# A change to a kernel

A Trainium2 kernel in raw Bass. Each change is traced through the code before it is run; then its result is given, and at the end why.

## The inputs

From the reference program:

~~~python
kernel_name = 'mk_adj_ffn_d1_adj_r2_e019e5'
_drawn_inputs = setup_inputs
def setup_inputs(seed: int=0):
    np.random.seed(seed)
    _w = jnp.asarray
    def _rec_inputs():
        import jax
        import jax.numpy as jnp
        _gk = jax.random.key(seed)
        x = -0.0005207 + 1.001 * jax.random.normal(jax.random.fold_in(_gk, 1), (8192, 128), jnp.float32)
        _a = jax.random.bernoulli(jax.random.fold_in(_gk, 2), 0.000488281, (8192, 8192))
        _a = jnp.logical_or(_a, jnp.swapaxes(_a, -1, -2))
        _a = jnp.logical_or(_a, jnp.eye(8192, dtype=bool))
        _af = _a.astype(jnp.float32)
        _af = _af * jax.random.uniform(jax.random.fold_in(_gk, 3), (8192, 8192), jnp.float32, 0.05, 1)
        adj = _af
        return (x, adj)
    x, adj = _rec_inputs()
    def _L0_gnn_setup():
        import jax, jax.numpy as jnp
        import numpy as np
        N = 4096
        F_IN = 128
        F_OUT = 128
        key = jax.random.key(seed)
        k1, k2, k3 = jax.random.split(key, 3)
        H = jax.random.normal(k1, (N, F_IN), dtype=jnp.float32)
        A_tilde = jax.random.uniform(k2, (N, N), dtype=jnp.float32)
        limit = np.sqrt(6.0 / (F_IN + F_OUT)).astype(np.float32)
        W = jax.random.uniform(k3, (F_IN, F_OUT), dtype=jnp.float32, minval=-limit, maxval=limit)
        return {'H': H, 'A_tilde': A_tilde, 'W': W}
    _L0_gnn_all = _L0_gnn_setup()
    _L0_gnn_in = {k: v for k, v in _L0_gnn_all.items() if k in ('W',)}
    del _L0_gnn_all
    def _L0_ffn_setup():
        import jax, jax.numpy as jnp
        import numpy as np
        B, K, D = (256, 16, 128)
        E = 32
        H = int(D * 0.25)
        key = jax.random.key(seed)
        ks = jax.random.split(key, 7)
        d_rs = D ** (-0.5)
        h_rs = H ** (-0.5)
        x = jax.random.normal(ks[0], (B, K, D), dtype=jnp.float32)
        router_w = jax.random.uniform(ks[1], (E, D), jnp.float32, -d_rs, d_rs)
        router_b = jax.random.uniform(ks[2], (E,), jnp.float32, -d_rs, d_rs)
        W1 = jax.random.uniform(ks[3], (E, D, H), jnp.float32, -h_rs, h_rs)
        b1 = jax.random.uniform(ks[4], (E, H), jnp.float32, -h_rs, h_rs)
        W2 = jax.random.uniform(ks[5], (E, H, D), jnp.float32, -d_rs, d_rs)
        b2 = jax.random.uniform(ks[6], (E, D), jnp.float32, -d_rs, d_rs)
        return {'x': x, 'router_w': router_w, 'router_b': router_b, 'W1': W1, 'b1': b1, 'W2': W2, 'b2': b2}
    _L0_ffn_all = _L0_ffn_setup()
    _L0_ffn_in = {k: v for k, v in _L0_ffn_all.items() if k in ('router_w', 'router_b', 'W1', 'b1', 'W2', 'b2')}
    del _L0_ffn_all
    return {'x': x, 'adj': adj, 'L0_gnn_W': _L0_gnn_in['W'], 'L0_ffn_router_w': _L0_ffn_in['router_w'], 'L0_ffn_router_b': _L0_ffn_in['router_b'], 'L0_ffn_W1': _L0_ffn_in['W1'], 'L0_ffn_b1': _L0_ffn_in['b1'], 'L0_ffn_W2': _L0_ffn_in['W2'], 'L0_ffn_b2': _L0_ffn_in['b2']}
def setup_inputs(seed=0):
    import zlib
    import numpy as np
    out = dict(_drawn_inputs(seed))
    spreads = {}
    factors = {'L0_ffn_b1': 4.286}
    for name, (base, spread) in spreads.items():
        noise = np.random.default_rng([zlib.crc32(name.encode()), seed]).standard_normal(out[name].shape)
        drawn = base * np.exp(spread * noise) if base else spread * noise
        out[name] = jnp.asarray(drawn.astype(out[name].dtype))
    for name, factor in factors.items():
        out[name] = (out[name] * factor).astype(out[name].dtype)
    return out
~~~

## The kernel

This version passes the check below. Parts that the changes do not touch are left out, as marked.

~~~python
from contextlib import ExitStack
import concourse.bass as bass
from concourse import mybir
def gnn_ffn_kernel(nc, x, adj, adj_t, pack, gnn_w, router_w, router_b, w1, b1, w2, b2, out):
    F32, BF16, U32, I32 = mybir.dt.float32, mybir.dt.bfloat16, mybir.dt.uint32, mybir.dt.int32
    ALU, ACT, AX = mybir.AluOpType, mybir.ActivationFunctionType, mybir.AxisListType
    N, D = x.shape
    E, _, HID = w1.shape
    P = 128
    SQ = 32
    A = B = P // SQ
    G = A * B
    ROWS = G * SQ
    STRIPS = N // ROWS
    TQ = 4
    QS = STRIPS // TQ
    HB = B // 2
# ... lines 18 to 21 left out
    EC = P // HID
    SLICES = E // EC
    EPS = 1e-5
    RAW = 3
    SLOTS = 21
# ... lines 27 to 38 stand in the diff
    order2 = [s for s in reversed(range(STRIPS)) if not kept(s, STRIPS - 1)]
    def pieces_of(n):
# ... lines 41 to 58 left out
    place = {p: i for i, (p, _) in enumerate(phase1)}
# ... lines 60 to 71 left out
    before, n = {}, 0
# ... lines 73 to 95 left out
    ffn = [s for s in range(STRIPS) if s not in order2] + order2
    ready = [done_2[s] - 1 - N1 if s in order2 else 0 for s in ffn]
    end = len(phase2) - 1
    QUARTERS = 4
    steps_at = {}
    def step(i, *what):
        steps_at.setdefault(i, []).append(what)
    at = -8
    for n in range(NR):
        at = max(ready[n], at + 8)
        step(at, "message", n)
# ... lines 107 to 117 stand in the diff
        step(at + 7, "choose", n)
# ... lines 119 to 130 stand in the diff
    step(at + 5, "route", m)
    step(at + 7, "choose", m)
# ... lines 133 to 148 stand in the diff
            return ctx.enter_context(nc.sbuf_tensor(name, shape, dt))
        def sem(name):
            return ctx.enter_context(nc.semaphore(name))
        raw = sb("raw", [P, RAW, HG, CW])
        turned = sb("turned", [P, SLOTS, HB, ROWS])
        g = sb("g", [P, STRIPS, B, D])
        prod = sb("prod", [P, STRIPS, ROWS])
# ... lines 156 to 158 left out
        ident = sb("ident", [P, P])
# ... lines 160 to 166 left out
        b1_t = sb("b1_t", [P, SLICES])
        b2_sum = sb("b2_sum", [3 * E, D], BF16)
        xs = sb("xs", [P, 2, B, D])
        stats = sb("stats", [P, B, 6])
        mv = sb("mv", [P, B, 2])
        rstd = sb("rstd", [P, 2, B])
# ... lines 173 to 178 stand in the diff
        w2_sb = spare(1, 0, SLICES * D).rearrange("p (c d) -> p c d", c=SLICES)
# ... lines 180 to 189 stand in the diff
        b2_part = spare(6, B * D + 2 * D, 3 * D // 2).bitcast(BF16)[0:3 * E, :]\
            .rearrange("p (k d) -> p k d", k=3)
        which = spare(7, 0, B * P)
        count = spare(7, B * P, B * E).rearrange("p (b e) -> p b e", b=B)
        ident_b = spare(7, B * P + B * E, P // 2).bitcast(BF16)
        number = spare(7, B * P + B * E + P // 2, P // 2).bitcast(BF16)[0:E, :]
# ... lines 196 to 198 left out
        def slot(p):
            kind, k, _ = slot_of[p]
# ... lines 201 to 209 left out
        raw_flat = raw[:, :, :, :].rearrange("p k g c -> p (k g c)")
        cut = [0]
        def room(size):
# ... lines 213 to 227 stand in the diff
            cut2[0] += size
# ... lines 229 to 248 stand in the diff
        po = banks[6]
        pm = banks[7]
        rt, rz, ro = banks[2], banks[3], banks[4]
# ... lines 252 to 286 left out
        f_relu = sem("f_relu")
# ... lines 288 to 301 stand in the diff
        r_t = sem("r_t")
        r_z = sem("r_z")
        r_hid = sem("r_hid")
# ... lines 305 to 313 stand in the diff
        @block.sync
        def _(sp):
            for n, (s, u, q) in enumerate(chunks1):
                if n >= RAW:
                    m = n - RAW
                    if pieces_of(m):
                        sp.wait_ge(piece_turned, landed[pieces_of(m)[-1]] + 1)
                    if summed_upto[m]:
                        sp.wait_ge(raw_summed, summed_upto[m])
                    sp.wait_ge(raw_by_act, act_upto[m])
                sp.dma_start(raw[:, n % RAW, :, :], adj[s, u, q]).then_inc(raw_in[n % RAW], 16)
            def load_piece(p):
                s, t, h = p
                if slot_free[p] > 0:
                    sp.wait_ge(piece_used, slot_free[p])
                sp.dma_start(slot(p), adj_t[s, t, h]).then_inc(piece_in[slot_of[p][1]], 16)
            def load_weights(k):
                if k == 0:
                    sp.wait_ge(f_tile_experts, 1)
                if k >= RING:
                    sp.wait_ge(r_o, k - RING + 1)
                _, experts_of = nc.values_load_multi_w_load_instructions(
                    tile_expert[0:1, TG * k:TG * k + TG], engines=[mybir.EngineType.SP], min_val=0, max_val=E - 1)
                for j, e in enumerate(experts_of):
# ... lines 338 to 350 stand in the diff
                if i == FIRST_GROUP + AHEAD:
# ... lines 352 to 361 stand in the diff
            pool.memset(quads[:, :, :], 0.0).then_inc(const_pool, 1)
            pool.memset(eps[:, :], EPS).then_inc(const_pool, 1)
            pool.wait_ge(const_pool, 3)
            pool.affine_select(out=ident[:, :], in_=ident[:, :], compare_op=ALU.not_equal, fill=1.0, base=0,
                               pattern=[[-1, P]], channel_multiplier=1).then_inc(const_pool, 1)
            for a in range(A):
                pool.affine_select(out=quads[:, :, :], in_=quads[:, :, :], compare_op=ALU.not_equal, fill=1.0,
                                   base=-SQ * a, pattern=[[0, A], [-1, SQ]], channel_multiplier=1)\
                    .then_inc(const_pool, 1)
                pool.wait_ge(const_pool, 5 + a)
            def load_x(k, s):
                if 2 <= k < STRIPS + 2:
                    pool.wait_ge(g_ready, 2 * (k - 1))
# ... lines 375 to 382 stand in the diff
                pool.dma_start(b2_sb[E * k:E * k + E, :], b2).then_inc(b2_in, 16)
            pool.dma_start(w1_sb, w1.rearrange("e d h -> d e h")).then_inc(experts_in, 16)
            pool.dma_start(w2_sb, w2.rearrange("(c e) h d -> (e h) c d", e=EC)).then_inc(experts_in, 16)
            pool.iota(count, pattern=[[0, B], [1, E]], base=-E, channel_multiplier=0,
                      allow_small_or_imprecise_dtypes=True).then_inc(experts_set, 1)
            pool.tensor_copy(ident_b, ident[:, :]).then_inc(experts_set, 1)
            pool.iota(which[0:E, 0:P], pattern=[[0, P]], base=0, channel_multiplier=1,
                      allow_small_or_imprecise_dtypes=True).then_inc(experts_set, 1)
            for e in range(EC):
                pool.wait_ge(experts_set, 3 + e)
                pool.iota(member[HID * e:HID * e + HID, :], pattern=[[EC, SLICES]], base=e, channel_multiplier=0,
                          allow_small_or_imprecise_dtypes=True).then_inc(experts_set, 1)
# ... lines 395 to 449 stand in the diff
            act.dma_start(rw_nat[:, :], router_w).then_inc(const_dma, 16)
            act.dma_start(b1_nat[:, :], b1.rearrange("(c e) h -> c (e h)", e=EC)).then_inc(const_dma, 16)
            act.dma_start(rb[:, :], router_b.rearrange("(o e) -> o e", o=1).broadcast_to((P, E)))\
# ... lines 453 to 461 left out
            def save(s):
                act.wait_ge(piece_used, done_1[s])
                nc.scalar.activation(prod[:, s, :], open_1[s % BANKS1][:, :], ACT.Copy).then_inc(prod_saved, 1)
# ... lines 465 to 472 left out
            for n, (s, u, q) in enumerate(chunks1):
# ... lines 474 to 489 left out
                if n == 2:
                    act.wait_ge(const_turned, 1)
                    nc.scalar.activation(rw_t[:, :], pm[:, 0:E], ACT.Copy)
                    nc.scalar.activation(b1_t[:, :], pm[:, E:E + SLICES], ACT.Copy).then_inc(const_kept, 1)
# ... lines 494 to 498 left out
                save(r)
# ... lines 500 to 507 stand in the diff
                ins.then_inc(f_msg, 1)
                norm_root_(STRIPS + n)
            def flip(n):
                act.wait_ge(f_y_turned, n + 1)
                nc.scalar.activation(y_t[n % 2], pm[:, :], ACT.Copy).then_inc(f_y_t, 1)
            def choose(n):
                act.wait_ge(f_hot_turned, n - NR + 1)
                nc.scalar.activation(hot_t[n % 2], pm[0:3 * E, :], ACT.Copy).then_inc(f_hot, 1)
            def group(k):
# ... lines 517 to 523 stand in the diff
                        w = weights[(TG * (k - 1) + j) % WEIGHTS]
# ... lines 525 to 534 stand in the diff
                    if n > NR:
                        act.wait_ge(f_hid, SLICES * (n - NR))
                    nc.scalar.activation(which, pm[:, :], ACT.Copy).then_inc(f_which, 1)
# ... lines 538 to 557 left out
        def _(dve):
            links = [0]
            def chain(ins):
                links[0] += 1
                ins.then_inc(dve_chain, 1)
                dve.wait_ge(dve_chain, links[0])
# ... lines 564 to 586 left out
            def finish_sums(s, u):
                mine = slice(HB * u, HB * u + HB)
# ... lines 589 to 591 left out
                nc.vector.tensor_tensor(g[:, s, mine, :], xs[:, s % 2, mine, :],
                                        rowscale[:, s, mine].unsqueeze(2).broadcast_to((P, HB, D)),
                                        ALU.mult).then_inc(g_ready, 1)
# ... lines 595 to 604 left out
            for n, (s, u, q) in enumerate(chunks1):
                dve.wait_ge(raw_in[n % RAW], CHUNK_IN * (n // RAW + 1))
                if act_groups[n] < HG:
                    nc.vector.tensor_reduce(part[:, s % 2, u, act_groups[n]:HG, q], raw[:, n % RAW, act_groups[n]:HG, :],
                                            AX.X, ALU.add).then_inc(raw_summed, 1)
# ... lines 610 to 618 left out
            def merge(s):
                dve.wait_ge(piece_used, done_2[s])
                dve.wait_ge(prod_saved, STRIPS)
                nc.vector.tensor_tensor(prod[:, s, :], open_2[s % BANKS2][:, :], prod[:, s, :], ALU.add)\
                    .then_inc(prod_saved, 1)
            def message(n):
                k = STRIPS + n
# ... lines 626 to 633 stand in the diff
            def route(n):
                def wide(v):
# ... lines 636 to 642 stand in the diff
                chain(nc.vector.tensor_reduce(best[:, :], logit[:, :, :], AX.X, ALU.max))
                chain(nc.vector.tensor_tensor(hit[:, :, :], logit[:, :, :], wide(best[:, :]), ALU.is_equal))
# ... lines 645 to 651 stand in the diff
                    dve.wait_ge(f_hot_turned, n - NR)
                nc.vector.tensor_tensor(onehot, count[:, :, :].unsqueeze(2).broadcast_to((P, B, 3, E)),
                                        first[:, :].unsqueeze(2).unsqueeze(3).broadcast_to((P, B, 3, E)),
# ... lines 655 to 692 stand in the diff
                    if k >= 2:
                        dve.wait_ge(r_z, k - 1)
                    nc.vector.tensor_copy(y_tile_t[k % 2], rt[:, :]).then_inc(r_t, 1)
                if k >= 2:
# ... lines 697 to 708 stand in the diff
                    k = SLICES * (n - NR) + c
                    dve.wait_ge(f_relu, k + 1)
                    nc.vector.scalar_tensor_tensor(hid[k % 3], which, member[:, c:c + 1], hid[k % 3],
                                                   ALU.is_equal, ALU.mult).then_inc(f_hid, 1)
            def emit(n):
                dve.wait_ge(f_o_part, SLICES * (n - NR + 1))
                nc.vector.scalar_tensor_tensor(x1[:, n % 2, :, :], po[:, :].rearrange("p (b f) -> p b f", b=B), 0.0,
                                               x1[:, n % 2, :, :], ALU.max, ALU.add).then_inc(f_res, 1)
            for i in range(TAIL):
# ... lines 718 to 721 left out
                for what, *n in steps_at.get(i, []):
                    if what == "message":
                        message(*n)
                    elif what == "route":
                        route(*n)
                    elif what == "experts":
                        experts(*n)
                    elif what == "emit":
# ... lines 730 to 741 stand in the diff
            pe.wait_ge(const_dma, 16 * CONST_DMAS)
            nc.tensor.transpose(pm[:, 0:E], rw_nat[:, :], ident[0:E, 0:E])
            nc.tensor.transpose(pm[:, E:E + SLICES], b1_nat[:, :], ident[0:SLICES, 0:SLICES])\
# ... lines 745 to 796 left out
            def message(n):
                s = ffn[n]
                pe.wait_ge(prod_saved, saved_2.get(s, STRIPS))
                if 1 <= n <= NR:
                    pe.wait_ge(f_ranked, n)
# ... lines 802 to 819 left out
            def choose(n):
                pe.wait_ge(f_onehot, n + 1)
                for b in range(B):
                    ins = nc.tensor.matmul(pm[0:3 * E, b * P:b * P + P], onehot[:, b, :, :], ident_b,
                                           start=True, stop=True)
# ... lines 825 to 831 stand in the diff
                                     hot[:, b, :].unsqueeze(1).broadcast_to((P, B - 1 - b, E)),
                                     start=False, stop=False, skip_group_check=True)
                for b in range(B):
# ... lines 835 to 840 stand in the diff
                if k < GROUPS:
                    pe.wait_ge(tile_in[k % TILE_RING], 16 * (k // TILE_RING + 1))
# ... lines 843 to 850 stand in the diff
                    pe.wait_ge(weights_in[k1 % RING], 16 * TG * (k1 // RING + 1))
# ... lines 852 to 854 left out
                    for j in range(TG):
                        ins = nc.tensor.matmul(rz[0:HID, P * j:P * j + P], weights_of(k1, j)[:, 0:HID],
                                               y_tile_t[k1 % 2][:, P * j:P * j + P], start=True, stop=True)
                    ins.then_inc(r_z, 1)
                if 0 <= k - 2 < GROUPS:
                    k2 = k - 2
# ... lines 861 to 867 stand in the diff
                                               weights_of(k2, j)[0:HID + 1, HID:HID + D], start=True, stop=True)
                    ins.then_inc(r_o, 1)
            def experts(n, quarter):
                def hidden(c):
# ... lines 872 to 876 left out
                    if n == STRIPS - 2 and c < 2:
                        pe.wait_ge(r_res, GROUPS)
# ... lines 879 to 881 left out
                def output(c):
                    k = SLICES * (n - NR) + c
                    if c == 0:
                        if n == NR:
                            pe.wait_ge(b2_split, 1)
                        else:
                            pe.wait_ge(f_res, n - NR)
# ... lines 889 to 910 left out
            for i in range(TAIL):
                if i < len(phase2):
                    multiply(phase2[i])
                for what, *n in steps_at.get(i, []):
# ... lines 915 to 918 left out
                    elif what == "route":
                        route(*n)
                    elif what == "choose":
                        choose(*n)
                    elif what == "experts":
# ... lines 924 to 929 stand in the diff
        "L0_ffn_b2"]
def kernel(**inputs):
# ... lines 932 to 937 left out
    first = adj.reshape(16, 4, 32, 2, 2, 4, 4, 4, 32, 4).transpose(0, 3, 5, 7, 2, 4, 1, 9, 6, 8)
# ... lines 939 to 957 left out
~~~

## The check

Each version is built for the chip and then run in the instruction-level simulator with its race detector on. The run must end, and the outputs must be finite and agree with the reference within bounds. A version can fail by a data race, a semaphore race, a deadlock, NaN or inf, wrong values, a read of memory that it has not written, or a refusal by the build. The simulator fills memory that was never written with NaN and refuses most reads of bytes that still belong to an earlier tile. The race detector takes semaphore waits and drains, with what follows from them, as order. Queue order serves between TensorE's matmuls and transposes, except in the row-tile case below; on another engine it does not order a compute instruction's write after an earlier compute instruction's read, whatever the distance. It also counts as data races, when nothing orders them, two engines on one PSUM bank and 32-partition quadrant, reads included; two matmuls from different row tiles of one tiling mode into one bank and quadrant; and two Pool instructions in which different Q7 cores both read or both write the same 16 partitions, the cores being counted from each operand's start partition. A wait on an engine's compute instruction covers its earlier compute instructions. Most reads of SBUF or PSUM bytes last written under another tensor's name are refused, padding included.

## Change 1, to the kernel above

~~~diff
--- before.py
+++ after.py
@@ -27,12 +27,14 @@
     SLOTS2 = 10
     BANKS1, BANKS2 = 6, 2
     LATE = 2
-    NR = 12
+    NR = 14
     BLOCKS = NR * B
     TILES = BLOCKS + E - 1
     TG = 4
     GROUPS = -(-TILES // TG)
     PACKED = HID + D + 1
+    WIDE = 2 * D + 1
+    NOWHERE = 1 << 20
     def kept(s, t):
         return t <= s + KEEP[s]
     chunks1 = [(s, u, q) for s in range(STRIPS) for u in range(2) for q in reversed(range(QS))]
@@ -107,11 +109,11 @@
         step(at + 4, "flip", n)
         step(at + 5, "route", n)
         step(at + 7, "rank", n)
-    step(at + 7, "place")
-    PLACED = at + 7
-    at += 15
+        step(at + 9, "mark", n)
+    PLACED = at + 9
+    FIRST_GROUP = PLACED + 9
     for n in range(NR, STRIPS - 2):
-        at = max(ready[n], at)
+        at = max(ready[n], PLACED + 1)
         step(at, "message", n)
         step(at + 4, "flip", n)
         step(at + 5, "route", n)
@@ -119,12 +121,11 @@
         for c in range(QUARTERS):
             step(at + 8, "experts", n, c)
         step(at + 9, "emit", n)
-        at += 9
-    FIRST_GROUP = at + 1
+        FIRST_GROUP = max(FIRST_GROUP, at + 10)
     for k in range(GROUPS + 2):
-        step(min(end - 1, FIRST_GROUP + k // 2), "group", k)
+        step(min(end - 1, FIRST_GROUP + k), "group", k)
     m, n = STRIPS - 2, STRIPS - 1
-    at = max(ready[m], FIRST_GROUP + GROUPS // 2 + 1)
+    at = max(ready[m], FIRST_GROUP) + 1
     assert at + 7 < end
     step(at, "message", m)
     step(at + 4, "flip", m)
@@ -133,16 +134,14 @@
     steps_at.setdefault(end, []).extend([
         ("experts", m, 0), ("message", n), ("experts", m, 1), ("flip", n), ("experts", m, 2),
         ("route", n), ("experts", m, 3), ("choose", n), ("emit", m)])
-    adds = {0: range(0, 4), 1: range(4, 7), 3: range(7, 9)}
     for c in range(QUARTERS):
-        steps_at[end] += [("experts", n, c)] + [("add", k) for k in adds.get(c, ())]
-    steps_at[end] += [("emit", n)] + [("add", k) for k in range(9, NR)]
+        steps_at[end] += [("experts", n, c)]
+    steps_at[end] += [("emit", n)]
     TAIL = end + 1
     x_v = x.rearrange("(s p b) f -> s p b f", s=STRIPS, b=B)
     out_v = out.rearrange("(s p b) f -> s p b f", s=STRIPS, b=B)
-    y_rows = nc.dram_tensor("y_rows", (GROUPS * TG * P, D), F32, kind="Internal").ap()
-    z_rows = nc.dram_tensor("z_rows", (GROUPS * TG * P, D), F32, kind="Internal").ap()
-    y_rows_v, z_rows_v = (v.rearrange("(g k p) f -> g p k f", k=TG, p=P) for v in (y_rows, z_rows))
+    sorted_rows = nc.dram_tensor("sorted_rows", (GROUPS * TG * P, WIDE), F32, kind="Internal").ap()
+    sorted_v = sorted_rows.rearrange("(g k p) f -> g p k f", k=TG, p=P)
     ctx = ExitStack()
     with ctx:
         def sb(name, shape, dt=F32):
@@ -173,6 +172,7 @@
         best = sb("best", [P, B])
         first = sb("first", [P, B])
         discard = sb("discard", [P, 2, CW], BF16)
+        no_row = sb("no_row", [P, WIDE])
         def spare(k, at, size):
             return turned[:, SLOTS - 8 + k, :, :].rearrange("p b r -> p (b r)")[:, at:at + size]
         w1_sb = spare(0, 0, E * HID).rearrange("p (e h) -> p e h", e=E)
@@ -180,10 +180,10 @@
         hid = [spare(2, 0, B * P), spare(2, B * P, B * P), spare(6, B * D, B * P)]
         x1 = spare(3, 0, 2 * B * D).rearrange("p (k b d) -> p k b d", k=2, b=B)
         def x1_of(n):
-            return prod[:, ffn[n], :].rearrange("p (b d) -> p b d", b=B) if n < NR else x1[:, n % 2, :, :]
+            return row_of(n)[:, :, D:2 * D] if n < NR else x1[:, n % 2, :, :]
         y = spare(6, 0, B * D).rearrange("p (b d) -> p b d", b=B)
         def y_of(n):
-            return y_all[n].rearrange("p (b d) -> p b d", b=B) if n < NR else y
+            return row_of(n)[:, :, 0:D] if n < NR else y
         hot_t = [spare(5, k * B * P // 2, B * P // 2).bitcast(BF16)[0:3 * E, :] for k in range(2)]
         logit, hit = (spare(4, B * P + k * B * E, B * E).rearrange("p (b e) -> p b e", b=B) for k in range(2))
         b2_sb, b2_rest = (spare(6, B * D + k * D, D)[0:3 * E, :] for k in range(2))
@@ -213,15 +213,20 @@
             cut[0] += size
             assert cut[0] <= RAW * HG * CW
             return raw_flat[:, cut[0] - size:cut[0]]
-        y_all = [room(B * D) for _ in range(NR)]
+        ROW_RING = 3
+        row = [room(B * WIDE).rearrange("p (b f) -> p b f", b=B) for _ in range(ROW_RING)]
+        def row_of(n):
+            return row[n % ROW_RING]
         hid_r = [room(TG * P) for _ in range(2)]
         RING = 7
         WEIGHTS = RING * TG
-        weights_at = cut[0]
         weights = [room(PACKED + 3)[:, 0:PACKED] for _ in range(WEIGHTS)]
-        TILE_RING, RES_RING = 4, 4
-        y_tile, res, y_tile_t = y_all[0:TILE_RING], y_all[TILE_RING:TILE_RING + RES_RING], y_all[8:10]
-        scratch = raw_flat[:, weights_at:cut[0]]
+        RES_RING = 7
+        res = [room(TG * D) for _ in range(RES_RING)]
+        TILE_RING = 5
+        prod_flat = prod[:, STRIPS - 11:STRIPS, :].rearrange("p s r -> p (s r)")
+        tile = [prod_flat[:, TG * WIDE * k:TG * WIDE * k + TG * WIDE].rearrange("p (k f) -> p k f", k=TG)
+                for k in range(TILE_RING)]
         cut2 = [SLOTS2 * HB * ROWS]
         turned_flat = turned[:, :, :, :].rearrange("p k b r -> p (k b r)")
         def room2(size):
@@ -229,20 +234,24 @@
             assert cut2[0] <= (SLOTS - 8) * HB * ROWS
             return turned_flat[:, cut2[0] - size:cut2[0]]
         y_t = [room2(B * P), spare(4, 0, B * P)]
-        onehot_all = room2(BLOCKS * E // 2).bitcast(BF16).rearrange("p (n b e) -> p n b e", n=NR, b=B)
+        y_tile_t = [room2(TG * P) for _ in range(2)]
+        onehot_r = [room2(B * E // 2).bitcast(BF16).rearrange("p (b e) -> p b e", b=B) for _ in range(2)]
         lower = room2(P // 2).bitcast(BF16)
         ones = room2(P // 2).bitcast(BF16)
-        upto = room2(E * E // 2).bitcast(BF16).rearrange("p (e f) -> p e f", e=E)
-        full = room2(BLOCKS)
-        tile_no = room2(GROUPS * TG)
-        rank_all = room2(BLOCKS)
-        chosen = room2(BLOCKS)
+        one = room2(E)
+        steps = room2(TG)
+        tile_row = room2(GROUPS * TG)
+        opens_tile = room2(B * GROUPS * TG // 2).bitcast(BF16).rearrange("p (b k) -> p b k", b=B)
+        expert_no = room2(B).bitcast(BF16)[:, 0:B]
+        rank_row = room2(B)
         pos = room2(BLOCKS).bitcast(U32)
-        run = room2(E)
-        taken, last_tile, base = room2(E), room2(E), room2(E)
-        ranks = room2(B * E).rearrange("p (b e) -> p b e", b=B)
-        tile_e = room2(GROUPS * TG)
+        run, upto = [room2(E) for _ in range(2)], [room2(E) for _ in range(2)]
+        held, behind = room2(E), room2(E)
+        over, more, base, jump, gap, start, change = (room2(E) for _ in range(7))
+        wants = room2(E * TG).rearrange("p (e k) -> p e k", e=E)
+        ranks, late = (spare(4, B * P + (2 + k) * B * E, B * E).rearrange("p (b e) -> p b e", b=B) for k in range(2))
         tile_expert = room2(GROUPS * TG).bitcast(I32)
+        out_row = room2(GROUPS * TG).bitcast(U32)
         banks = [ctx.enter_context(nc.psum_tensor(f"bank{i}", [P, 512], F32)) for i in range(8)]
         open_1, open_2 = banks[0:4] + banks[6:8], banks[0:2]
         pz = banks[4:6]
@@ -288,14 +297,17 @@
         f_hid = sem("f_hid")
         f_o_part = sem("f_o_part")
         f_res = sem("f_res")
-        stored = [sem(f"stored{i}") for i in range(2)]
+        stored = sem("stored")
         sort_set = sem("sort_set")
         zeroed = sem("zeroed")
         f_rank_made = sem("f_rank_made")
         f_ranked = sem("f_ranked")
         f_placed = sem("f_placed")
+        f_marked = sem("f_marked")
+        f_tiles_counted = sem("f_tiles_counted")
+        f_numbered = sem("f_numbered")
         f_tile_experts = sem("f_tile_experts")
-        rows_sorted = sem("rows_sorted")
+        rows_sorted = [sem(f"rows_sorted{i}") for i in range(ROW_RING)]
         weights_in = [sem(f"weights_in{i}") for i in range(RING)]
         tile_in = [sem(f"tile_in{i}") for i in range(TILE_RING)]
         r_turned = sem("r_turned")
@@ -305,9 +317,6 @@
         r_o = sem("r_o")
         r_res = sem("r_res")
         res_out = [sem(f"res_out{i}") for i in range(RES_RING)]
-        rows_back = [sem(f"rows_back{n}") for n in range(NR)]
-        f_added = sem("f_added")
-        stored_r = sem("stored_r")
         CONST_DMAS = 4
         CHUNK_IN = 16
         block = ctx.enter_context(nc.Block())
@@ -338,13 +347,14 @@
                     sp.dma_start(weights[(TG * k + j) % WEIGHTS],
                                  pack[bass.ds(e, 1)].rearrange("o p f -> (o p) f")).then_inc(weights_in[k % RING], 16)
             def load_first_tiles():
-                sp.wait_ge(rows_sorted, 16 * BLOCKS)
+                for i in range(ROW_RING):
+                    sp.wait_ge(rows_sorted[i], 16 * B * len(range(i, NR, ROW_RING)))
                 for k in range(TILE_RING):
-                    sp.dma_start(y_tile[k].rearrange("p (k f) -> p k f", k=TG), y_rows_v[k]).then_inc(tile_in[k], 16)
+                    sp.dma_start(tile[k], sorted_v[k]).then_inc(tile_in[k], 16)
             AHEAD = 6
             loads_at = {}
             for k in range(GROUPS):
-                at = PLACED + 10 + 2 * k if k < RING else FIRST_GROUP + AHEAD + (k - RING + 2) // 2
+                at = PLACED + 9 + 2 * k if k < RING else max(PLACED + 9 + 2 * RING, FIRST_GROUP + AHEAD + k - RING + 2)
                 loads_at.setdefault(min(at, end), []).append(k)
             for i, p in enumerate(phase2):
                 load_piece(p)
@@ -352,10 +362,10 @@
                     load_first_tiles()
                 for k in loads_at.get(i, []):
                     load_weights(k)
-            for n in range(NR):
-                sp.wait_ge(f_added, n + 1)
-                sp.dma_start(out_v[ffn[n]], prod[:, ffn[n], :].rearrange("p (b f) -> p b f", b=B)).then_inc(stored_r, 16)
-            sp.wait_ge(stored_r, 16 * NR)
+            for n in range(NR, STRIPS):
+                sp.wait_ge(f_res, n - NR + 1)
+                sp.dma_start(out_v[ffn[n]], x1[:, n % 2, :, :]).then_inc(stored, 16)
+            sp.wait_ge(stored, 16 * (STRIPS - NR))
         @block.gpsimd
         def _(pool):
             pool.memset(ident[:, :], 0.0).then_inc(const_pool, 1)
@@ -375,8 +385,17 @@
                 elif k >= 2:
                     pool.wait_ge(f_y, k - 1 - STRIPS)
                 pool.dma_start(xs[:, k % 2, :, :], x_v[s]).then_inc(x_in[k % 2], 16)
+            pool.memset(no_row[:, 0:2 * D], 0.0).then_inc(sort_set, 1)
+            pool.memset(no_row[:, 2 * D:WIDE].bitcast(I32), NOWHERE).then_inc(sort_set, 1)
+            pool.wait_ge(sort_set, 2)
+            FILL_FROM, FILL = 11, 5
             for s in range(STRIPS):
                 load_x(s, s)
+                if s >= FILL_FROM:
+                    for k in range(FILL * (s - FILL_FROM), min(GROUPS, FILL * (s - FILL_FROM + 1))):
+                        pool.dma_start(sorted_v[k], no_row[:, :].unsqueeze(1).broadcast_to((P, TG, WIDE)))\
+                            .then_inc(zeroed, 16)
+            assert FILL * (STRIPS - FILL_FROM) >= GROUPS
             load_x(STRIPS, ffn[0])
             pool.wait_ge(piece_used, N1)
             for k in range(3):
@@ -395,55 +414,46 @@
             pool.wait_ge(experts_set, 3 + EC)
             pool.tensor_copy(number, which[0:E, 0:P]).then_inc(experts_set, 1)
             load_x(STRIPS + 1, ffn[1])
-            zeros = y_all[NR - 1]
             pool.wait_ge(raw_by_act, act_upto[-1])
-            pool.memset(zeros, 0.0).then_inc(sort_set, 1)
             pool.memset(lower, 1.0).then_inc(sort_set, 1)
             pool.memset(ones, 1.0).then_inc(sort_set, 1)
-            pool.memset(upto, 1.0).then_inc(sort_set, 1)
-            pool.memset(run, 0.0).then_inc(sort_set, 1)
-            pool.iota(full, pattern=[[P, BLOCKS]], base=0, channel_multiplier=0,
+            pool.memset(one, 1.0).then_inc(sort_set, 1)
+            for v in (run[0], held, behind):
+                pool.memset(v, 0.0).then_inc(sort_set, 1)
+            pool.iota(steps, pattern=[[P, TG]], base=0, channel_multiplier=0,
                       allow_small_or_imprecise_dtypes=True).then_inc(sort_set, 1)
-            pool.iota(tile_no, pattern=[[1, GROUPS * TG]], base=0, channel_multiplier=0,
+            pool.iota(tile_row, pattern=[[P, GROUPS * TG]], base=0, channel_multiplier=0,
                       allow_small_or_imprecise_dtypes=True).then_inc(sort_set, 1)
-            pool.wait_ge(sort_set, 7)
+            pool.wait_ge(sort_set, 10)
             pool.affine_select(out=lower, in_=lower, compare_op=ALU.is_gt, fill=0.0, base=0,
                                pattern=[[1, P]], channel_multiplier=-1).then_inc(sort_set, 1)
-            pool.affine_select(out=upto, in_=upto, compare_op=ALU.is_ge, fill=0.0, base=0,
-                               pattern=[[1, E], [-1, E]], channel_multiplier=0).then_inc(sort_set, 1)
-            for n in range(1, NR + 1):
-                load_x(STRIPS + n + 1, ffn[n + 1])
-                for k in range(4 * (n - 1), min(GROUPS, 4 * n)):
-                    pool.dma_start(y_rows_v[k], zeros.rearrange("p (k f) -> p k f", k=TG)).then_inc(zeroed, 16)
             pool.wait_ge(zeroed, 16 * GROUPS)
-            pool.wait_ge(f_placed, 1)
-            for j in range(BLOCKS):
-                n, b = j // B, j % B
-                pool.indirect_dma_start(out=y_rows, out_offset=bass.IndirectOffsetOnAxis(ap=pos[:, j:j + 1], axis=0),
-                                        in_=y_all[n][:, D * b:D * b + D], in_offset=None).then_inc(rows_sorted, 16)
-                if j == BLOCKS // 2:
-                    load_x(STRIPS + NR + 2, ffn[NR + 2])
-            def store(n):
-                pool.wait_ge(f_res, n - NR + 1)
-                pool.dma_start(out_v[ffn[n]], x1[:, n % 2, :, :]).then_inc(stored[n % 2], 16)
-            load_x(STRIPS + NR + 3, ffn[NR + 3])
+            for n in range(NR):
+                if n + 2 < STRIPS:
+                    load_x(STRIPS + n + 2, ffn[n + 2])
+                if n >= ROW_RING:
+                    pool.wait_ge(rows_sorted[n % ROW_RING], 16 * B * (n // ROW_RING))
+                pool.iota(row_of(n)[:, :, 2 * D:WIDE].bitcast(I32), pattern=[[1, B], [1, 1]], base=ROWS * ffn[n],
+                          channel_multiplier=B).then_inc(f_numbered, 1)
+                pool.wait_ge(f_numbered, n + 1)
+                pool.wait_ge(f_placed, n + 1)
+                for b in range(B):
+                    j = B * n + b
+                    pool.indirect_dma_start(out=sorted_rows,
+                                            out_offset=bass.IndirectOffsetOnAxis(ap=pos[:, j:j + 1], axis=0),
+                                            in_=row_of(n)[:, b, :], in_offset=None)\
+                        .then_inc(rows_sorted[n % ROW_RING], 16)
             for n in range(NR, STRIPS - 2):
-                store(n)
+                load_x(STRIPS + n + 2, ffn[n + 2])
             for k in range(GROUPS):
                 pool.wait_ge(r_res, k + 1)
-                pool.dma_start(z_rows_v[k], res[k % RES_RING].rearrange("p (k f) -> p k f", k=TG))\
-                    .then_inc(res_out[k % RES_RING], 16)
+                for j in range(TG):
+                    pool.indirect_dma_start(out=out, in_offset=None, in_=res[k % RES_RING][:, D * j:D * j + D],
+                                            out_offset=bass.IndirectOffsetOnAxis(
+                                                ap=out_row[:, TG * k + j:TG * k + j + 1], axis=0),
+                                            bounds_check=N - 1, oob_is_err=False).then_inc(res_out[k % RES_RING], 16)
             for i in range(RES_RING):
-                pool.wait_ge(res_out[i], 16 * len(range(i, GROUPS, RES_RING)))
-            for j in range(BLOCKS):
-                n, b = j // B, j % B
-                pool.indirect_dma_start(out=y_all[n][:, D * b:D * b + D], out_offset=None, in_=z_rows,
-                                        in_offset=bass.IndirectOffsetOnAxis(ap=pos[:, j:j + 1], axis=0))\
-                    .then_inc(rows_back[n], 16)
-            for n in range(STRIPS - 2, STRIPS):
-                store(n)
-            for i in range(2):
-                pool.wait_ge(stored[i], (STRIPS - NR) // 2 * 16)
+                pool.wait_ge(res_out[i], 16 * TG * len(range(i, GROUPS, RES_RING)))
         @block.scalar
         def _(act):
             act.dma_start(w_sb[:, :], gnn_w).then_inc(const_dma, 16)
@@ -500,8 +510,10 @@
             def message(n):
                 s = ffn[n]
                 act.wait_ge(f_prod_w, n + 1)
+                if ROW_RING <= n < NR:
+                    act.wait_ge(rows_sorted[n % ROW_RING], 16 * B * (n // ROW_RING))
                 if n >= NR + 2:
-                    act.wait_ge(stored[n % 2], (n - NR) // 2 * 16)
+                    act.wait_ge(stored, 16 * (n - NR - 1))
                 for b in range(B):
                     ins = nc.scalar.activation(x1_of(n)[:, b, :], pm[:, b * D:b * D + D], ACT.Relu,
                                                scale=rowscale[:, s, b:b + 1])
@@ -517,7 +529,7 @@
                 if 0 <= k - 1 < GROUPS:
                     act.wait_ge(r_z, k)
                     if k == 1:
-                        act.wait_ge(f_tile_experts, 2)
+                        act.wait_ge(f_tile_experts, 1)
                     if k - 1 >= 2:
                         act.wait_ge(r_o, k - 2)
                     for j in range(TG):
@@ -525,10 +537,9 @@
                         ins = nc.scalar.activation(hid_r[(k - 1) % 2][0:HID, P * j:P * j + P],
                                                    rz[0:HID, P * j:P * j + P], ACT.Relu, bias=w[0:HID, HID + D:PACKED])
                     ins.then_inc(r_hid, 1)
-                if k + TILE_RING < GROUPS:
-                    act.wait_ge(r_turned, k + 1)
-                    act.dma_start(y_tile[k % TILE_RING].rearrange("p (k f) -> p k f", k=TG), y_rows_v[k + TILE_RING])\
-                        .then_inc(tile_in[k % TILE_RING], 16)
+                if TILE_RING <= k + 2 < GROUPS:
+                    act.wait_ge(r_res, k + 2 - TILE_RING + 1)
+                    act.dma_start(tile[(k + 2) % TILE_RING], sorted_v[k + 2]).then_inc(tile_in[(k + 2) % TILE_RING], 16)
             def experts(n, quarter):
                 if quarter == 0:
                     act.wait_ge(f_which_made, n - NR + 1)
@@ -626,8 +637,6 @@
                 dve.wait_ge(x_in[k % 2], 16 * (k // 2 + 1))
                 dve.wait_ge(f_msg, n + 1)
                 chain(nc.vector.tensor_tensor(x1_of(n), xs[:, k % 2, :, :], x1_of(n), ALU.add))
-                if n == NR - 1:
-                    dve.wait_ge(zeroed, 16 * GROUPS)
                 if n > NR:
                     dve.wait_ge(f_y_turned, n)
                 layer_norm(k, x1_of(n), y_of(n), f_y)
@@ -636,7 +645,7 @@
                     return v.unsqueeze(2).broadcast_to((P, B, E))
                 if n == 0:
                     dve.wait_ge(experts_set, 4 + EC)
-                    dve.wait_ge(sort_set, 9)
+                    dve.wait_ge(sort_set, 11)
                 dve.wait_ge(f_logits, n + 1)
                 chain(nc.vector.tensor_tensor(logit[:, :, :], pm[:, 0:B * E].rearrange("p (b e) -> p b e", b=B),
                                               rb[:, :].unsqueeze(1).broadcast_to((P, B, E)), ALU.add))
@@ -645,7 +654,7 @@
                 chain(nc.vector.tensor_tensor(hit[:, :, :], hit[:, :, :], count[:, :, :], ALU.mult))
                 chain(nc.vector.tensor_reduce(first[:, :], hit[:, :, :], AX.X, ALU.min))
                 if n < NR:
-                    nc.vector.tensor_tensor(onehot_all[:, n, :, :], count[:, :, :], wide(first[:, :]), ALU.is_equal)\
+                    nc.vector.tensor_tensor(onehot_r[n % 2], count[:, :, :], wide(first[:, :]), ALU.is_equal)\
                         .then_inc(f_onehot, 1)
                     return
                 if n > NR:
@@ -655,38 +664,48 @@
                                         ALU.is_equal)\
                     .then_inc(f_onehot, 1)
             def rank(n):
+                def wide(v):
+                    return v.unsqueeze(1).broadcast_to((P, B, E))
+                in_strip = pm[:, 0:B * E].rearrange("p (b e) -> p b e", b=B)
+                before, now = run[n % 2], run[(n + 1) % 2]
                 dve.wait_ge(f_rank_made, n + 1)
-                chain(nc.vector.tensor_tensor(ranks, pm[:, 0:B * E].rearrange("p (b e) -> p b e", b=B),
-                                              run.unsqueeze(1).broadcast_to((P, B, E)), ALU.add))
-                chain(nc.vector.tensor_tensor(run, run, pm[:, B * E:B * E + E], ALU.add))
-                chain(nc.vector.tensor_tensor(ranks, ranks, onehot_all[:, n, :, :], ALU.mult))
-                nc.vector.tensor_reduce(rank_all[:, B * n:B * n + B], ranks, AX.X, ALU.add).then_inc(f_ranked, 1)
-            def place_rows():
-                dve.wait_ge(f_ranked, NR)
-                full_e = scratch[:, 0:E * BLOCKS].rearrange("p (e k) -> p e k", e=E)
-                chain(nc.vector.tensor_tensor(full_e, run.unsqueeze(2).broadcast_to((P, E, BLOCKS)),
-                                              full.unsqueeze(1).broadcast_to((P, E, BLOCKS)), ALU.is_gt))
-                chain(nc.vector.tensor_reduce(taken, full_e, AX.X, ALU.add))
-                upto_e = scratch[:, 0:E * E].rearrange("p (e f) -> p e f", e=E)
-                chain(nc.vector.tensor_tensor(upto_e, upto, taken.unsqueeze(1).broadcast_to((P, E, E)), ALU.mult))
-                chain(nc.vector.tensor_reduce(last_tile, upto_e, AX.X, ALU.add))
-                chain(nc.vector.tensor_tensor(base, last_tile, taken, ALU.subtract))
-                mine = scratch[:, 0:BLOCKS * E].rearrange("p (n b e) -> p n b e", n=NR, b=B)
-                chain(nc.vector.tensor_tensor(mine, onehot_all,
-                                              base.unsqueeze(1).unsqueeze(1).broadcast_to((P, NR, B, E)), ALU.mult))
-                chain(nc.vector.tensor_reduce(chosen, mine.rearrange("p n b e -> p (n b) e"), AX.X, ALU.add))
-                nc.vector.scalar_tensor_tensor(pos, chosen, float(P), rank_all, ALU.mult, ALU.add)\
-                    .then_inc(f_placed, 1)
-                before_e = scratch[0:1, 0:GROUPS * TG * E].rearrange("p (k e) -> p k e", e=E)
-                chain(nc.vector.tensor_tensor(before_e,
-                                              last_tile[0:1, :].unsqueeze(1).broadcast_to((1, GROUPS * TG, E)),
-                                              tile_no[0:1, :].unsqueeze(2).broadcast_to((1, GROUPS * TG, E)), ALU.is_le))
-                chain(nc.vector.tensor_reduce(tile_e[0:1, :], before_e, AX.X, ALU.add))
-                nc.vector.tensor_scalar(tile_expert[0:1, :], tile_e[0:1, :], float(E - 1), None, ALU.min)\
-                    .then_inc(f_tile_experts, 1)
-                for k in range(2):
-                    ins = nc.vector.memset(hid_r[k][HID:HID + 1, :], 1.0)
-                ins.then_inc(f_tile_experts, 1)
+                if n > 0:
+                    dve.wait_ge(f_tiles_counted, n)
+                chain(nc.vector.tensor_tensor(now, before, pm[:, B * E:B * E + E], ALU.add))
+                chain(nc.vector.tensor_tensor(over, now, held, ALU.subtract))
+                chain(nc.vector.tensor_tensor(wants, over.unsqueeze(2).broadcast_to((P, E, TG)),
+                                              steps.unsqueeze(1).broadcast_to((P, E, TG)), ALU.is_gt))
+                chain(nc.vector.tensor_reduce(more, wants, AX.X, ALU.add))
+                chain(nc.vector.tensor_tensor_scan(upto[n % 2], one, more, 0.0 if n == 0 else upto[(n + 1) % 2][:, E - 1:E],
+                                                   ALU.mult, ALU.add))
+                chain(nc.vector.tensor_tensor(base, upto[n % 2], more, ALU.subtract))
+                chain(nc.vector.tensor_tensor(gap, held, before, ALU.subtract))
+                chain(nc.vector.scalar_tensor_tensor(jump, base, float(P), behind, ALU.mult, ALU.subtract))
+                chain(nc.vector.tensor_tensor(start, behind, gap, ALU.subtract))
+                chain(nc.vector.tensor_tensor(late, in_strip, wide(gap), ALU.is_ge))
+                chain(nc.vector.tensor_tensor(late, late, wide(jump), ALU.mult))
+                ins = nc.vector.tensor_tensor(ranks, in_strip, wide(start), ALU.add)
+                ins.then_inc(f_ranked, 1)
+                dve.wait_ge(f_ranked, n + 1)
+                chain(nc.vector.tensor_tensor(ranks, ranks, late, ALU.add))
+                chain(nc.vector.tensor_tensor(ranks, ranks, onehot_r[n % 2], ALU.mult))
+                chain(nc.vector.tensor_reduce(rank_row, ranks, AX.X, ALU.add))
+                nc.vector.tensor_copy(pos[:, B * n:B * n + B], rank_row).then_inc(f_placed, 1)
+                nc.vector.tensor_scalar(expert_no, first[:, :], float(E), None, ALU.add)
+                nc.vector.tensor_tensor(opens_tile, rank_row.unsqueeze(2).broadcast_to((P, B, GROUPS * TG)),
+                                        tile_row.unsqueeze(1).broadcast_to((P, B, GROUPS * TG)), ALU.is_equal)\
+                    .then_inc(f_marked, 1)
+                chain(nc.vector.scalar_tensor_tensor(held, more, float(P), held, ALU.mult, ALU.add))
+                chain(nc.vector.scalar_tensor_tensor(change, upto[n % 2], float(P), behind, ALU.mult, ALU.subtract))
+                chain(nc.vector.scalar_tensor_tensor(change, more, 0.0, change, ALU.is_gt, ALU.mult))
+                chain(nc.vector.tensor_tensor(behind, behind, change, ALU.add))
+            def mark(n):
+                if n == 0:
+                    for k in range(2):
+                        nc.vector.memset(hid_r[k][HID:HID + 1, :], 1.0)
+                if n == NR - 1:
+                    dve.wait_ge(f_tiles_counted, NR)
+                    nc.vector.tensor_copy(tile_expert[0:1, :], rz[0:1, 0:GROUPS * TG]).then_inc(f_tile_experts, 1)
             def group(k):
                 if k < GROUPS:
                     dve.wait_ge(r_turned, k + 1)
@@ -697,12 +716,13 @@
                     k -= 2
                     dve.wait_ge(r_o, k + 1)
                     if k >= RES_RING:
-                        dve.wait_ge(res_out[k % RES_RING], 16 * (k // RES_RING))
-                    nc.vector.tensor_copy(res[k % RES_RING], ro[:, :]).then_inc(r_res, 1)
-            def add(n):
-                dve.wait_ge(rows_back[n], 16 * B)
-                nc.vector.scalar_tensor_tensor(x1_of(n), y_all[n].rearrange("p (b f) -> p b f", b=B), 0.0, x1_of(n),
-                                               ALU.max, ALU.add).then_inc(f_added, 1)
+                        dve.wait_ge(res_out[k % RES_RING], 16 * TG * (k // RES_RING))
+                    nc.vector.tensor_copy(out_row[:, TG * k:TG * k + TG],
+                                          tile[k % TILE_RING][:, :, 2 * D:WIDE].bitcast(U32).rearrange("p k o -> p (k o)"))
+                    nc.vector.scalar_tensor_tensor(res[k % RES_RING].rearrange("p (k f) -> p k f", k=TG),
+                                                   ro[:, :].rearrange("p (k f) -> p k f", k=TG), 0.0,
+                                                   tile[k % TILE_RING][:, :, D:2 * D], ALU.max, ALU.add)\
+                        .then_inc(r_res, 1)
             def experts(n, quarter):
                 dve.wait_ge(f_which, n - NR + 1)
                 for c in range(2 * quarter, 2 * quarter + 2):
@@ -730,12 +750,10 @@
                         emit(*n)
                     elif what == "rank":
                         rank(*n)
-                    elif what == "place":
-                        place_rows()
+                    elif what == "mark":
+                        mark(*n)
                     elif what == "group":
                         group(*n)
-                    elif what == "add":
-                        add(*n)
         @block.tensor
         def _(pe):
             pe.wait_ge(const_pool, 8)
@@ -825,7 +843,7 @@
                 ins.then_inc(f_hot_turned, 1)
             def rank(n):
                 pe.wait_ge(f_onehot, n + 1)
-                hot = onehot_all[:, n, :, :]
+                hot = onehot_r[n % 2]
                 nc.tensor.matmul(pm[:, 0:B * E], lower, hot, start=True, stop=False, skip_group_check=True)
                 for b in range(B - 1):
                     nc.tensor.matmul(pm[:, E * (b + 1):B * E], ones,
@@ -835,6 +853,12 @@
                     ins = nc.tensor.matmul(pm[:, B * E:B * E + E], ones, hot[:, b, :],
                                            start=False, stop=(b == B - 1), skip_group_check=True)
                 ins.then_inc(f_rank_made, 1)
+            def mark(n):
+                pe.wait_ge(f_marked, n + 1)
+                for b in range(B):
+                    ins = nc.tensor.matmul(rz[0:1, 0:GROUPS * TG], expert_no[:, b:b + 1], opens_tile[:, b, :],
+                                           start=(n == 0 and b == 0), stop=(n == NR - 1 and b == B - 1))
+                ins.then_inc(f_tiles_counted, 1)
             def group(k):
                 def weights_of(k, j):
                     return weights[(TG * k + j) % WEIGHTS]
@@ -843,8 +867,7 @@
                     if k >= 1:
                         pe.wait_ge(r_t, k)
                     for j in range(TG):
-                        ins = nc.tensor.transpose(rt[:, P * j:P * j + P], y_tile[k % TILE_RING][:, D * j:D * j + D],
-                                                  ident[:, :])
+                        ins = nc.tensor.transpose(rt[:, P * j:P * j + P], tile[k % TILE_RING][:, j, 0:D], ident[:, :])
                     ins.then_inc(r_turned, 1)
                 if 0 <= k - 1 < GROUPS:
                     k1 = k - 1
@@ -861,7 +884,7 @@
                     pe.wait_ge(r_hid, k2 + 1)
                     if k2 >= 1:
                         pe.wait_ge(r_res, k2)
-                    if k2 == 0:
+                    if k2 == 0 and STRIPS - 2 > NR:
                         pe.wait_ge(f_relu, SLICES * (STRIPS - 2 - NR))
                     for j in range(TG):
                         ins = nc.tensor.matmul(ro[:, D * j:D * j + D], hid_r[k2 % 2][0:HID + 1, P * j:P * j + P],
@@ -924,6 +947,8 @@
                         experts(*n)
                     elif what == "rank":
                         rank(*n)
+                    elif what == "mark":
+                        mark(*n)
                     elif what == "group":
                         group(*n)
 _INS = ["x", "adj", "L0_gnn_W", "L0_ffn_router_w", "L0_ffn_router_b", "L0_ffn_W1", "L0_ffn_b1", "L0_ffn_W2",
~~~

### Trace

1. Hunks in order.
   - Schedule: `NR` 12→14, `WIDE`, `NOWHERE`; "mark" steps replace "place"; one group per step; "add" steps gone.
   - Memory: `sorted_rows` replaces two DRAM tensors. New `no_row`, `row` ring of 3, `res` ring of 7, `tile` ring of 5 inside `prod`, a new `room2` list, and `ranks`/`late` in spare 4.
   - Semaphores: `f_marked`, `f_tiles_counted`, `f_numbered`, `rows_sorted[3]`, one `stored`.
   - SP: weight-load times, final stores. Pool: fills, iota of row numbers, scatters to `sorted_rows` and to `out`.
   - ACT: ring waits and tile loads. DVE: incremental `rank`, `mark`, a fused residual. PE: `mark` into `rz`.

2. Space. ROWS=512, STRIPS=16, B=4, SLICES=8, BLOCKS=56, TILES=87, GROUPS=22, so 88 tiles. One raw chunk is 4096 floats per partition (8192·8192/128 chunks/128), so raw has 12288. Rooms: 3·4·257=3084; +1024=4108; +28·164=8700; +7·512=12284. That fits by four floats.
   `room2` has 3·1024=3072 floats: 512+1024+128+64+64+32+4+88+176+4+4+56+128+64+224+128+88+88=2876. Spare 4 ends at 512+128·4=1024, exactly full. The tiles need 5·1028=5140 of 11·512=5632.

3. Total SBUF. raw 49152, turned 86016, g and prod 65536, xs 4096, discard 2048, ident 512 bytes make 207360. The Trainium skill's SBUF page leaves about 208 KiB, 212992 bytes. Small tensors, some on left-out lines, add roughly 3.5 KB, and `no_row` adds 1028. The exact total cannot be formed, but the estimate of about 212000 stays under.

4. Does the new owner of raw bytes wait for the phase 1 readers? ACT `message(0)` waits `f_prod_w`. PE first waits `prod_saved` at 16 or more, and those saves follow `piece_used` for strip 15, which needs the last g and so the last DVE sums. Pool's iota comes after `piece_used` N1, `g_ready` 32 (in `load_x(17)`) and `raw_by_act`. All readers are covered.

5. Row ring. For n=3, ACT waits `rows_sorted[0]` ≥ 64 before writing D:2D. DVE writes y only after `f_msg`; Pool waits the same 64 before iota. n=13 uses slot 1 with 64·4=256. `sp.wait_ge` totals are 64·5, 64·5, 64·4, matching 14 strips. Each later increment needs the next `f_placed`, so no count is met early. Row numbers are 512s+4p+b, the layout of `x_v`.

6. Fill. s=11..15 at five each covers 22 groups. `sort_set` 2 precedes the DMA reads of `no_row`, and `zeroed` 352 precedes the scatters; the fills now read `no_row`, which nothing rewrites, so the removed DVE wait on `zeroed` has nothing left to guard. `sort_set` then counts 2+3+3+2=10 and the affine makes 11, which DVE waits for.

7. Rank arithmetic, strip 0 with an expert of 150 rows: over=150, wants at 0 and 128 give more=2. The scan yields inclusive tiles, base=upto−2, gap=0, jump=128·base, and positions run from 128·base. held=256, behind=128·upto. Next strip, 120 rows: gap=106, over=14, more=1. Ranks 0..105 go to behind−106+r, and the others to 128·base+r−106. No collision. `more` is at most 4, and tiles are at most 56+31=87.

8. DVE hazards in `rank`. Are `before`/`now` and both `upto` overwritten while read? Each operation passes through `chain`. `opens_tile` and `expert_no` have no chain before the next `held` update, but that update touches neither, and the following chained wait covers them. Before rewriting, `rank(n)` waits `f_tiles_counted` n, which follows PE's read. `onehot_r[n%2]` is reused two strips later, after `f_rank_made`. The last pm read is the `ranks` add; `f_ranked` sits on it, and PE message n waits `f_ranked` n up to n=14.

9. `mark` on PE. Its output is `rz[0:1, 0:88]` in bank 3, with start only at n=0,b=0 and stop at n=13,b=3. Apart from these marks and the later groups, phase 2 uses banks 0,1 (open), 4,5,6,7, so nobody else clears bank 3 while the marks accumulate. ACT's old saves from bank 3 precede `prod_saved` 16. Expert = first+32 is exact in bf16. Every opened tile has a row at its multiple of 128; an unopened tile gives expert 0, a legal index. Could group 0's `rz` matmul hit DVE's `tile_expert` read? PE waits `weights_in`, and SP issues weights after `f_tile_experts`. Closed.

10. The `hid_r` ones row is written in `mark(0)`, before the `f_tile_experts` increment. ACT waits that at k=1, and PE waits `r_hid`.

11. Tiles in `prod`. Floats 2560..7699 are strips 5..15. `load_first_tiles` waits all scatters, after messages 0..13 have read prod. Messages 14 and 15 use the last two of the descending `order2`; KEEP is left out, but these are low strips, naturally 1 and 0. Nothing printed puts them at 5 or more. The reads are of `prod` under its own name.

12. Group loop. At k=3 ACT waits `r_res` ≥ 1, then loads tile 5 into slot 0; k=10: `r_res` ≥ 8, tile 12 into slot 2, last used by group 7; k=19: `r_res` ≥ 17, tile 21 into slot 1, last used by 16. `r_res` follows PE's transpose and both DVE reads. DVE yields group k−3 at its step k−1, from PE step k−1 and ACT step k−2, so no cycle. `res` reuse at k=7 waits `res_out[0]` ≥ 64; k=21 waits 192. The 22 `out_row` ranges are disjoint.

13. SP order, with F=FIRST_GROUP=PLACED+9. Tiles load at index F+6, weights k<7 at F+2k, later ones at max(F+14, F+1+k). PE needs weight 6 at step F+7; SP reaches F+12 once piece F+2 or so is freed from ten slots. For k=13 SP waits `r_o` 7, from PE step F+8, while standing at F+14. No cycle. The assert `at + 7 < end` also puts F+6 below end, so tiles do load; phase2's length is not printed.

14. Tail. `range(NR, STRIPS-2)` is empty, so dropping the `f_relu` wait loses nothing: no strip's experts precede the groups. pz shares bank 4 with `ro`; `pe.wait_ge(r_res, GROUPS)` closes that. `x1` slots 0 and 1 serve n=14 and 15, stored by SP after `f_res`, with a final `stored` of 32. `load_x(31)` waits `f_y` 14.

15. Output scatter. Row numbers copied U32 to U32 stay below 2^24, so they are exact. Padding 1048576 exceeds N−1 and is skipped. The 7168 scattered rows plus 1024 stored ones cover out without overlap. Could whole-tensor treatment of `out` conflict with SP's stores? The passing version's 56 unordered scatters into `y_rows` were distinguished by their actual rows, and these rows are disjoint too. The residual operation takes one PSUM input and one SBUF input, which is legal.

16. No fault follows from the printed lines. The riskiest new access is tile DMA data over `prod`, closed by `sp.wait_ge(rows_sorted[i], ...)`. Left-out KEEP, phase2's length and the SBUF total keep some doubt. The forecast is a pass.

Verdict before the run: it passes the check (chance of passing: 80 in 100).

### Result

The version passed the check. It also gave the right result on a Trainium2 chip.

## Why change 1 passed

A near version failed with a semaphore race:

~~~text
SemaphoreRace: Activation (I-5043) waits for semaphore $161 rows_sorted >= 64, which can be met by Pool (I-2234) (incremented it to 16), Pool (I-2237) (incremented it to 32), Pool (I-2240) (incremented it to 48), Pool (I-2243) (incremented it to 64) and also by Pool (I-2254) (incremented it to 96), Pool (I-2257) (incremented it to 112), Pool (I-2260) (incremented it to 128), Pool (I-2268) (incremented it to 144): on hardware the wait may pass after either.
~~~

From that version to this one:

~~~diff
--- before.py
+++ after.py
@@ -308,5 +308,5 @@
         f_numbered = sem("f_numbered")
         f_tile_experts = sem("f_tile_experts")
-        rows_sorted = sem("rows_sorted")
+        rows_sorted = [sem(f"rows_sorted{i}") for i in range(ROW_RING)]
         weights_in = [sem(f"weights_in{i}") for i in range(RING)]
         tile_in = [sem(f"tile_in{i}") for i in range(TILE_RING)]
@@ -348,5 +348,6 @@
                                  pack[bass.ds(e, 1)].rearrange("o p f -> (o p) f")).then_inc(weights_in[k % RING], 16)
             def load_first_tiles():
-                sp.wait_ge(rows_sorted, 16 * BLOCKS)
+                for i in range(ROW_RING):
+                    sp.wait_ge(rows_sorted[i], 16 * B * len(range(i, NR, ROW_RING)))
                 for k in range(TILE_RING):
                     sp.dma_start(tile[k], sorted_v[k]).then_inc(tile_in[k], 16)
@@ -432,5 +433,5 @@
                     load_x(STRIPS + n + 2, ffn[n + 2])
                 if n >= ROW_RING:
-                    pool.wait_ge(rows_sorted, 16 * B * (n - ROW_RING + 1))
+                    pool.wait_ge(rows_sorted[n % ROW_RING], 16 * B * (n // ROW_RING))
                 pool.iota(row_of(n)[:, :, 2 * D:WIDE].bitcast(I32), pattern=[[1, B], [1, 1]], base=ROWS * ffn[n],
                           channel_multiplier=B).then_inc(f_numbered, 1)
@@ -441,5 +442,6 @@
                     pool.indirect_dma_start(out=sorted_rows,
                                             out_offset=bass.IndirectOffsetOnAxis(ap=pos[:, j:j + 1], axis=0),
-                                            in_=row_of(n)[:, b, :], in_offset=None).then_inc(rows_sorted, 16)
+                                            in_=row_of(n)[:, b, :], in_offset=None)\
+                        .then_inc(rows_sorted[n % ROW_RING], 16)
             for n in range(NR, STRIPS - 2):
                 load_x(STRIPS + n + 2, ffn[n + 2])
@@ -510,5 +512,5 @@
                 act.wait_ge(f_prod_w, n + 1)
                 if ROW_RING <= n < NR:
-                    act.wait_ge(rows_sorted, 16 * B * (n - ROW_RING + 1))
+                    act.wait_ge(rows_sorted[n % ROW_RING], 16 * B * (n // ROW_RING))
                 if n >= NR + 2:
                     act.wait_ge(stored, 16 * (n - NR - 1))
~~~

The easiest place to break was the reuse of a `row` slot while scatters of several strips are in flight. ACT `message(3)` rewrites slot 0, so strip 0's four scatters must have finished reading it.

The near version counted all scatters on one `rows_sorted` and waited `16 * B * (n - ROW_RING + 1)`, 64 at n=3. Pool issues strip 1's and strip 2's scatters on `f_placed` 2 and 3 without waiting for that ACT wait. The message shows it: the Activation wait for 64 can be met by I-2234 to I-2243 and also by I-2254 to I-2268. At 16 per scatter and four scatters per strip, the counts 96, 112 and 128 belong to strip 1 and 144 to the first scatter of strip 2. The rule is the message's; the Trainium skill's DMA page gives the same reason. Engines finish independently, so two DMAs in flight on one semaphore can fill a count before the first has landed; it asks for one semaphore per in-flight slot.

Here the increment is `.then_inc(rows_sorted[n % ROW_RING], 16)` and the wait is `16 * B * (n // ROW_RING)`. After 64, the next increment of `rows_sorted[0]` is strip 3's. It needs Pool's own wait for 64 and `f_placed` 4, which follows ACT `message(3)` and so its wait. Nothing else can meet the count. SP's three final waits, 320, 320 and 256, are full totals.

The trace in hindsight. The forecast was right. Step 5 decided it with correct counts, but its reason, "Each later increment needs the next f_placed", is loose. With one shared semaphore strip 1's increments also need the next `f_placed`, and that raced. What holds is that the next increment on the same slot is three strips later, behind `message(n)`.

False in step 8: "Each operation passes through `chain`". The `ranks` add (ordered by `f_ranked`), the `pos` copy, `expert_no` and `opens_tile` do not. False in step 15: "The passing version's 56 unordered scatters". With NR=12 it had 48.

Step 3's small tensors, step 11's strip order (KEEP) and step 13's phase2 length rested on left-out lines. The pass settles that the kernel fits and that these orders hold.

To carry over. When a change puts DMAs of several ring slots in flight and reuses a slot on a count, check that every increment of the semaphore that the wait does not count, from another slot or from the slot's own next use, is ordered after the wait or after the increments that the wait counts.
